# A change to a kernel

A Trainium2 kernel in Tile for eight cores. Each change is traced through the code before it is run; then its result is given, and at the end why.

## The inputs

From the reference program:

~~~python
kernel_name = 'mk_seq_preln_d1_jaxref_r8_8ba3ef'
~~~

The reference program's inputs, by name, type and shape, before any split over the cores:

~~~text
L0_attn_x: bfloat16 [4, 1024, 128]
L0_attn_Wq: bfloat16 [128, 128]
L0_attn_bq: bfloat16 [128]
L0_attn_Wk: bfloat16 [128, 128]
L0_attn_bk: bfloat16 [128]
L0_attn_Wv: bfloat16 [128, 128]
L0_attn_bv: bfloat16 [128]
L0_attn_Wo: bfloat16 [128, 128]
L0_attn_bo: bfloat16 [128]
L0_ffn_Wg: bfloat16 [128, 8]
L0_ffn_Ws1: bfloat16 [128, 256]
L0_ffn_Ws3: bfloat16 [128, 256]
L0_ffn_Ws2: bfloat16 [256, 128]
L0_ffn_We1: bfloat16 [8, 128, 256]
L0_ffn_We3: bfloat16 [8, 128, 256]
L0_ffn_We2: bfloat16 [8, 256, 128]
~~~

## The kernel

This version passes the check below.

~~~python
from contextlib import ExitStack
import ml_dtypes
import numpy as np
from concourse import bass, mybir
BF = mybir.dt.bfloat16
FH = mybir.dt.float16
F32 = mybir.dt.float32
ACT = mybir.ActivationFunctionType
ALU = mybir.AluOpType
ENG = mybir.EngineType
EPS = 1e-5
H, NS = 16, 4
MASKED = -60000.0
SCALE = 1.0 / float(np.sqrt(8.0))
def input_shard_spec():
    return {"L0_attn_x": (("core_a", "core_b"), None, None)}
def kernel(tc, ins, outs):
    nc = tc.nc
    out = outs[0]
    x = ins["L0_attn_x"]
    pid = nc.partition_id()
    par = nc.snap(pid & 1)
    k = np.arange(128)[:, None]
    i = np.arange(64)[None, :]
    masks = np.stack([np.where(k <= 2 * i + p, 0.0, MASKED) for p in range(2)], 0).astype(np.float16)
    mask_d = nc.inline_tensor(masks, name="causal_masks")
    hm = np.zeros((128, H, 128), np.float16)
    for h in range(H):
        hm[8 * h : 8 * h + 8, h, :] = 1.0
    hm_d = nc.inline_tensor(hm, name="head_masks")
    eyes = np.stack([np.eye(128, dtype=ml_dtypes.bfloat16).view(np.float16), np.eye(128, dtype=np.float16)], 1)
    id_d = nc.inline_tensor(eyes, name="idents_bf_fh")
    sel = np.zeros((8, 8, 128), np.float16)
    for e in range(8):
        sel[e, e, :] = 1.0
    sel_d = nc.inline_tensor(sel, name="expert_sel")
    with ExitStack() as st:
        cp = st.enter_context(tc.sbuf_pool(name="const", bufs=1))
        wk = st.enter_context(tc.sbuf_pool(name="work", bufs=2))
        pp = st.enter_context(tc.sbuf_pool(name="probs", bufs=8))
        sm = st.enter_context(tc.sbuf_pool(name="small", bufs=4))
        ff = st.enter_context(tc.sbuf_pool(name="ffn", bufs=4))
        psS = st.enter_context(tc.psum_pool(name="psS", bufs=2))
        psA = st.enter_context(tc.psum_pool(name="psA", bufs=1))
        fb = st.enter_context(tc.sbuf_pool(name="ffnb", bufs=18))
        tl = st.enter_context(tc.sbuf_pool(name="tail", bufs=10))
        psH = st.enter_context(tc.psum_pool(name="psH", bufs=2))
        x_sb = cp.tile([128, 8, 128], BF, name="x_sb")
        xv = x[0].rearrange("(s p) d -> p s d", p=128)
        idents = cp.tile([128, 2, 128], FH, name="idents")
        ident, idh = idents[:, 0, :].bitcast(BF), idents[:, 1, :]
        wraw = cp.tile([128, 4, 128], BF, name="wraw")
        bqk = cp.tile([128, 2], BF, name="bqk")
        hmask = cp.tile([128, H, 128], FH, name="hmask")
        bvo = cp.tile([128, 2, 128], BF, name="bvo")
        cmask = cp.tile([128, 64], FH, name="cmask")
        xq = cp.tile([128, NS, 128], BF, name="xq")
        wg = cp.tile([128, 8], BF, name="wg")
        esel = cp.tile([8, 8, 128], FH, name="esel")
        w1 = cp.tile([128, 9, 256], BF, name="w1")
        w3 = cp.tile([128, 9, 256], BF, name="w3")
        w2 = cp.tile([128, 9, 2, 128], BF, name="w2")
        def attn_in(nm):
            return ins["L0_attn_" + nm]
        def ffn_in(nm):
            return ins["L0_ffn_" + nm]
        nc.sync.dma_start(out=x_sb[:, 0:2, :], in_=xv[:, 0:2, :])
        nc.scalar.dma_start(out=idents[:], in_=id_d[:, :, :])
        nc.sync.dma_start(out=wraw[:, 0, :], in_=attn_in("Wq")[:, :])
        nc.scalar.dma_start(out=wraw[:, 1, :], in_=attn_in("Wk")[:, :])
        nc.sync.dma_start(out=hmask[:, 0:8, :], in_=hm_d[:, 0:8, :])
        nc.sync.dma_start(out=bqk[:, 0:1], in_=attn_in("bq")[:, None])
        nc.sync.dma_start(out=bqk[:, 1:2], in_=attn_in("bk")[:, None])
        nc.gpsimd.dma_start(out=cmask[:], in_=mask_d[bass.ds(par, 1), :, :].rearrange("o k i -> (o k) i"))
        nc.sync.dma_start(out=x_sb[:, 2:4, :], in_=xv[:, 2:4, :])
        nc.sync.dma_start(out=wraw[:, 2, :], in_=attn_in("Wv")[:, :])
        nc.sync.dma_start(out=bvo[:, 0, :], in_=attn_in("bv")[None, :].to_broadcast([128, 128]))
        nc.sync.dma_start(out=hmask[:, 8:16, :], in_=hm_d[:, 8:16, :])
        nc.sync.dma_start(out=x_sb[:, 4:8, :], in_=xv[:, 4:8, :])
        nc.sync.dma_start(out=wraw[:, 3, :], in_=attn_in("Wo")[:, :])
        nc.sync.dma_start(out=bvo[:, 1, :], in_=attn_in("bo")[None, :].to_broadcast([128, 128]))
        nc.gpsimd.dma_start(
            out=xq[:], in_=x[0].rearrange("(j p t) d -> p j t d", p=128, t=2)[:, :, bass.ds(par, 1), :].rearrange("p j t d -> p j (t d)")
        )
        nc.sync.dma_start(out=wg[:], in_=ffn_in("Wg")[:, :])
        nc.sync.dma_start(out=esel[:], in_=sel_d[:, :, :])
        nc.sync.dma_start(out=w1[:, 8, :], in_=ffn_in("Ws1")[:, :])
        nc.sync.dma_start(out=w3[:, 8, :], in_=ffn_in("Ws3")[:, :])
        nc.sync.dma_start(out=w2[:, 8], in_=ffn_in("Ws2").rearrange("(c f) d -> f c d", f=128))
        nc.sync.dma_start(out=w1[:, 0:8, :], in_=ffn_in("We1").rearrange("e d f -> d e f"))
        nc.sync.dma_start(out=w3[:, 0:8, :], in_=ffn_in("We3").rearrange("e d f -> d e f"))
        for c in range(2):
            nc.sync.dma_start(out=w2[:, 0:8, c, :], in_=ffn_in("We2").rearrange("e (c f) d -> c f e d", f=128)[c])
        nhalf = cp.tile([128, 8], F32, name="nhalf")
        vaug = cp.tile([128, 8, H, 9], BF, name="vaug")
        bqkf = cp.tile([128, 2], F32, name="bqkf")
        idf = cp.tile([128, 128], F32, name="idf")
        wT = cp.tile([128, 3, 128], BF, name="wT")
        woT = cp.tile([128, 128], F32, name="woT")
        epst = cp.tile([128, 1], F32, name="epst")
        xn = cp.tile([128, 8, 128], FH, name="xn")
        xT = cp.tile([128, 8, 128], FH, name="xT")
        kT = cp.tile([128, 8, 128], FH, name="kT")
        qm = [cp.tile([128, H, 128], FH, name=f"qm{j}") for j in range(NS)]
        mv = cp.tile([128, 8, 2], F32, name="mv")
        rstd = cp.tile([128, 8], F32, name="rstd")
        xb = cp.tile([128, NS, 128], F32, name="xb")
        osb = [cp.tile([128, 128], BF, name=f"osb{j}") for j in range(NS)]
        every = [cp.tile([128, 8, 128], BF, name=f"every{j}") for j in range(NS)]
        xTq = xT[:].rearrange("p s t -> p (s t)").rearrange("p (j i t) -> p j i t", j=NS, t=2)
        sched = tc.manual_schedule(engines={ENG.PE, ENG.Activation, ENG.DVE, ENG.Pool})
        st.enter_context(sched)
        qs = {}
        def bn(src, mvt):
            stt = sm.tile([128, 6], F32, name="bnst")
            nc.vector.bn_stats(stt[:], src)
            nc.vector.bn_aggr(mvt, stt[:])
        def p_stats(j):
            stt = sm.tile([128, 2, 6], F32, name="bnst2")
            for n in range(2):
                nc.vector.bn_stats(stt[:, n, :], x_sb[:, 2 * j + n, :])
            for n in range(2):
                nc.vector.bn_aggr(mv[:, 2 * j + n, :], stt[:, n, :])
        def p_rstd_pool(j):
            sl = slice(2 * j, 2 * j + 2)
            ve = sm.tile([128, 2], F32, name="ve")
            nc.vector.tensor_scalar_add(ve[:], mv[:, sl, 1], EPS)
            nc.gpsimd.tensor_tensor(rstd[:, sl], ve[:], nhalf[:, 0:2], ALU.pow)
        def p_xn(j, eng):
            for s in (2 * j, 2 * j + 1):
                eng.tensor_scalar(xn[:, s, :], x_sb[:, s, :], mv[:, s, 0:1], rstd[:, s : s + 1], ALU.subtract, ALU.mult)
        def p_xT_mm(j):
            pt = psH.tile([128, 2, 128], FH, tag="hg", name="pt")
            for s in (2 * j, 2 * j + 1):
                nc.tensor.transpose(pt[:, s - 2 * j, :], xn[:, s, :], idh)
            return pt
        def p_xT_cp(j, pt):
            nc.vector.tensor_copy(xT[:, 2 * j : 2 * j + 2, :], pt[:])
        def p_qk_mm(j):
            pk = psH.tile([128, 512], F32, tag="hg", name="pk")
            nc.tensor.matmul(pk[:, 0:128], wT[:, 0, :], xTq[:, j, :, bass.ds(par, 1)], start=True, stop=True)
            nc.tensor.matmul(pk[:, 256:512], wT[:, 1, :], xT[:, 2 * j : 2 * j + 2, :], start=True, stop=True)
            return pk
        def p_qk_cp(j, pk):
            q = wk.tile([128, 128], FH, name="q")
            qs[j] = q
            nc.vector.tensor_scalar_add(q[:], pk[:, 0:128], bqkf[:, 0:1])
            kp = pk[:, 256:512].rearrange("p (s t) -> p s t", s=2)
            kt = kT[:, 2 * j : 2 * j + 2, :]
            if j == 0:
                nc.scalar.activation(kt, kp, ACT.Identity, bias=bqkf[:, 1:2])
            else:
                nc.vector.tensor_scalar_add(kt, kp, bqkf[:, 1:2])
        def p_qm(j, eng, h0, n):
            eng.tensor_tensor(qm[j][:, h0 : h0 + n, :], qs[j][:].unsqueeze(1).to_broadcast([128, n, 128]), hmask[:, h0 : h0 + n, :], ALU.mult)
        def p_v_mm(j):
            pv_ = psH.tile([128, 2, 128], F32, tag="hg", name="pvp")
            for s in (2 * j, 2 * j + 1):
                nc.tensor.matmul(pv_[:, s - 2 * j, :], xT[:, s, :], wT[:, 2, :], start=True, stop=True)
            return pv_
        def p_v_cp(j, pv_):
            for s in (2 * j, 2 * j + 1):
                nc.vector.tensor_tensor(
                    vaug[:, s, :, 0:8],
                    pv_[:, s - 2 * j, :].rearrange("p (h d) -> p h d", h=H),
                    bvo[:, 0, :].rearrange("p (h d) -> p h d", h=H),
                    ALU.add,
                )
        def p_wT_mm(n):
            pw = psH.tile([128, 128], BF, tag="hg", name="pw")
            nc.tensor.transpose(pw[:], wraw[:, n, :], ident)
            return pw
        def p_wT_cp(n, pw):
            nc.vector.tensor_copy(woT[:] if n == 3 else wT[:, n, :], pw[:])
        units = []
        for j in range(NS):
            order = [2 * j, 2 * j + 1] + list(range(2 * j))
            for kb in order:
                if kb == 2 * j + 1:
                    units.append((j, kb, list(range(16)), 64))
                else:
                    units.append((j, kb, list(range(8)), 0))
                    units.append((j, kb, list(range(8, 16)), 0))
        n_u = len(units)
        s_tiles, p_tiles, pv_t = {}, {}, {}
        last_of = {j: max(u for u in range(n_u) if units[u][0] == j) for j in range(NS)}
        pv_left = {j: sum(len(un[2]) for un in units if un[0] == j) for j in range(NS)}
        pv_first = {j: True for j in range(NS)}
        def e_qk(u):
            j, kb, heads, c0 = units[u]
            n = len(heads)
            s = psS.tile([128, 1024], F32, tag="S", name="S")
            s_tiles[u] = s
            for g in range(2):
                hs = heads[g * n // 2 : (g + 1) * n // 2]
                m = kb >= 2 * j
                nc.tensor.matmul(
                    s[:, 512 * g : 512 * (g + 1)], kT[:, kb, :], qm[j][:, hs[0] : hs[-1] + 1, c0:128], start=True, stop=not m
                )
                if m:
                    sv = s[:, 512 * g : 512 * (g + 1)].rearrange("p (h q) -> p h q", h=n // 2)[:, :, 0:64]
                    nc.tensor.matmul(sv, idh, cmask[:].unsqueeze(1).to_broadcast([128, n // 2, 64]), start=False, stop=True)
        def e_exp(u):
            j, kb, heads, c0 = units[u]
            n, w = len(heads), 128 - c0
            p = pp.tile([128, n, w], BF, tag="P", name="P")
            p_tiles[u] = p
            nc.scalar.activation(p[:], s_tiles.pop(u)[:].rearrange("p (h q) -> p h q", h=n), ACT.Exp, scale=SCALE)
        def e_pv(u):
            j, kb, heads, c0 = units[u]
            if j not in pv_t:
                pv_t[j] = psA.tile([128, H, 9], F32, tag="pv", name="pv")
            p = p_tiles.pop(u)
            for a, h in enumerate(heads):
                pv_left[j] -= 1
                nc.tensor.matmul(
                    pv_t[j][c0:128, h, :], p[:, a, :], vaug[:, kb, h, :], start=pv_first[j], stop=pv_left[j] == 0, skip_group_check=True
                )
                pv_first[j] = False
        x1s, x2Ts, ys = {}, {}, {}
        def misc(shape, dt, name):
            return psA.tile(shape, dt, tag="misc", name=name)
        def g_post(j):
            pv = pv_t[j]
            rl = sm.tile([128, H], F32, name="rl")
            nc.vector.reciprocal(rl[:], pv[:, :, 8])
            a = wk.tile([128, H, 8], F32, name="a")
            nc.vector.tensor_tensor(a[:], pv[:, :, 0:8], rl[:].unsqueeze(2).to_broadcast([128, H, 8]), ALU.mult)
            yield
            pt = misc([128, 128], F32, "pat")
            nc.tensor.transpose(pt[:], a[:].rearrange("p h d -> p (h d)"), idf[:])
            yield
            aT = wk.tile([128, 128], F32, name="aT")
            nc.vector.tensor_copy(aT[:], pt[:])
            po = misc([128, 128], F32, "po")
            nc.tensor.matmul(po[:], aT[:], woT[:], start=True, stop=True)
            yield
            x1 = wk.tile([128, 128], F32, name="x1")
            x1s[j] = x1
            nc.vector.tensor_tensor(x1[:], po[:], xb[:, j, :], ALU.add)
            mv2 = sm.tile([128, 2], F32, name="mv2")
            bn(x1[:], mv2[:])
            ve = sm.tile([128, 1], F32, name="ve2")
            nc.vector.tensor_scalar_add(ve[:], mv2[:, 1:2], EPS)
            r2 = sm.tile([128, 1], F32, name="r2")
            nc.gpsimd.tensor_tensor(r2[:], ve[:], nhalf[:, 0:1], ALU.pow)
            yield
            xn2 = wk.tile([128, 128], FH, name="xn2")
            nc.vector.tensor_scalar(xn2[:], x1[:], mv2[:, 0:1], r2[:], ALU.subtract, ALU.mult)
            pt2 = misc([128, 128], FH, "pt2")
            nc.tensor.transpose(pt2[:], xn2[:], idh)
            yield
            x2T = wk.tile([128, 9, 128], FH, name="x2T")
            x2Ts[j] = x2T
            nc.vector.tensor_copy(x2T[:, 8, :], pt2[:])
            pg = misc([128, 8], F32, "pg")
            pgs[j] = pg
            nc.tensor.matmul(pg[:], x2T[:, 8, :], wg[:], start=True, stop=True)
            yield
        pgs = {}
        def e_gate(j):
            th = sm.tile([128, 8], F32, name="th")
            nc.scalar.activation(th[:], pgs[j][:], ACT.Tanh, scale=0.5)
            return th
        def e_topk(th):
            g = sm.tile([128, 8], F32, name="g")
            nc.vector.tensor_scalar(g[:], th[:], 0.5, 0.5, ALU.mult, ALU.add)
            m8 = sm.tile([128, 8], F32, name="m8")
            nc.vector.max(m8[:], g[:])
            den = sm.tile([128, 1], F32, name="den")
            nc.vector.memset(m8[:, 2:8], -1.0)
            nc.vector.tensor_tensor(den[:], m8[:, 0:1], m8[:, 1:2], ALU.add)
            rest = sm.tile([128, 8], F32, name="rest")
            nc.vector.match_replace(rest[:], m8[:], g[:], 0.0)
            rden = sm.tile([128, 1], F32, name="rden")
            nc.vector.reciprocal(rden[:], den[:])
            seln = sm.tile([128, 8], F32, name="seln")
            nc.vector.tensor_tensor(seln[:], g[:], rest[:], ALU.subtract)
            wgt = sm.tile([128, 8], FH, name="wgt")
            nc.vector.tensor_scalar(wgt[:], seln[:], rden[:], None, ALU.mult)
            return wgt
        def e_wgt_mm(wgt):
            pwt = misc([8, 128], FH, "pwt")
            nc.tensor.transpose(pwt[:], wgt[:], idh)
            return pwt
        def e_wgt_cp(pwt):
            wgT = sm.tile([8, 128], FH, name="wgT")
            nc.vector.tensor_copy(wgT[:], pwt[:])
            return wgT
        def e_wx_mm(wgT, c):
            pb = psH.tile([128, 4, 128], F32, tag="hg", name="pb")
            for e in range(4):
                nc.tensor.matmul(pb[:, e, :], esel[:, 4 * c + e, :], wgT[:], start=True, stop=True)
            return pb
        def e_wx(j, pb, c):
            x2T = x2Ts[j]
            nc.vector.tensor_tensor(x2T[:, 4 * c : 4 * c + 4, :], pb[:], x2T[:, 8, :].unsqueeze(1).to_broadcast([128, 4, 128]), ALU.mult)
        def g_route(j):
            th = e_gate(j)
            yield
            pwt = e_wgt_mm(e_topk(th))
            yield
            wgT = e_wgt_cp(pwt)
            pb = e_wx_mm(wgT, 0)
            yield
            e_wx(j, pb, 0)
            pb = e_wx_mm(wgT, 1)
            yield
            e_wx(j, pb, 1)
        def mm_h(o, j, e):
            for f in range(2):
                nc.tensor.matmul(o[:, f, :], w1[:, e, 128 * f : 128 * f + 128], x2Ts[j][:, 8, :], start=True, stop=True)
        def mm_g(o, j, e):
            for f in range(2):
                nc.tensor.matmul(o[:, f, :], w3[:, e, 128 * f : 128 * f + 128], x2Ts[j][:, e, :], start=True, stop=True)
        def mm_y(j, b, e, first, last):
            for f in range(2):
                nc.tensor.matmul(ys[j][:], b[:, f, :], w2[:, e, f, :], start=first and f == 0, stop=last and f == 1)
        ORDER = (8, 0, 1, 2, 3, 4, 5, 6, 7)
        prods = {}
        def f_mm(j, e):
            hg = psH.tile([128, 2, 2, 128], F32, tag="hg", name="hg")
            mm_h(hg[:, 0], j, e)
            mm_g(hg[:, 1], j, e)
            return hg
        def f_tanh(hg):
            t = ff.tile([128, 2, 128], BF, name="t")
            nc.scalar.activation(t[:], hg[:, 0], ACT.Tanh, scale=0.5)
            return t
        def f_prod(j, e, hg, t):
            a = ff.tile([128, 2, 128], BF, name="fa")
            nc.vector.scalar_tensor_tensor(a[:], t[:], 1.0, hg[:, 0], ALU.add, ALU.mult)
            b = fb.tile([128, 2, 128], BF, name="fb")
            nc.vector.tensor_tensor(b[:], a[:], hg[:, 1], ALU.mult)
            prods[j, e] = b[:]
        def e_out(j, k):
            nc.vector.scalar_tensor_tensor(osb[j][:], ys[j][:], k, x1s[j][:], ALU.mult, ALU.add)
        def wide_h(s, j, es):
            for n, e in enumerate(es):
                mm_h(s[:, n], j, e)
        def wide_g(s, j, es):
            for n, e in enumerate(es):
                mm_g(s[:, n], j, e)
        def wide_silu(h, es):
            a = tl.tile([128, len(es), 2, 128], BF, tag="tsilu", name="tsilu")
            nc.scalar.activation(a[:], h[:, 0 : len(es)], ACT.Silu)
            return a
        def wide_prod(a, g, j, es, k):
            b = tl.tile([128, len(es), 2, 128], BF, tag="tprod", name="tprod")
            nc.vector.scalar_tensor_tensor(b[:], a[:], k, g[:, 0 : len(es)], ALU.mult, ALU.mult)
            for n, e in enumerate(es):
                prods[j, e] = b[:, n]
        def wide_tile():
            s = psS.tile([128, 2, 2, 2, 128], F32, tag="S", name="S")
            return s[:, 0], s[:, 1]
        def tail(j, jp, left):
            jobs = [left[n : n + 2] for n in range(0, len(left), 2)]
            post = g_post(j)
            def job(es):
                h, g = wide_tile()
                wide_h(h, jp, es)
                wide_g(g, jp, es)
                return es, g, wide_silu(h, es)
            def job_end(es, g, a):
                wide_prod(a, g, jp, es, 2.0)
            next(post)
            live = [job(es) for es in jobs[:2]]
            next(post)
            next(post)
            next(post)
            for jb in live:
                job_end(*jb)
            live = [job(es) for es in jobs[2:]]
            next(post)
            for jb in live:
                job_end(*jb)
            next(post)
            th = e_gate(j)
            hg = psH.tile([128, 2, 1, 2, 128], F32, tag="hg", name="hg8")
            mm_h(hg[:, 0, 0], j, 8)
            mm_g(hg[:, 1, 0], j, 8)
            pairs = [[0, 1], [2, 3], [4, 5], [6, 7]]
            silu = [None] * 4
            h_t, g_t = [None] * 4, [None] * 4
            a8 = wide_silu(hg[:, 0], [8])
            for n in range(2):
                h_t[n], g_t[n] = wide_tile()
                wide_h(h_t[n], j, pairs[n])
                silu[n] = wide_silu(h_t[n], pairs[n])
            if jp is not None:
                ys[jp] = psA.tile([128, 128], F32, tag="pv", name="y_prev")
                for e in ORDER:
                    mm_y(jp, prods[jp, e], e, e == 8, e == 7)
            wgt = e_topk(th)
            pwt = e_wgt_mm(wgt)
            e_out(jp, 1.0 / 6.0)
            send(jp)
            wide_prod(a8, hg[:, 1], j, [8], 1.0)
            wgT = e_wgt_cp(pwt)
            for c in range(2):
                e_wx(j, e_wx_mm(wgT, c), c)
            h_t[2] = psA.tile([128, 2, 2, 128], F32, tag="pv", name="h45")[:]
            wide_h(h_t[2], j, pairs[2])
            silu[2] = wide_silu(h_t[2], pairs[2])
            ys[j] = misc([128, 128], F32, "y")
            mm_y(j, prods[j, 8], 8, True, False)
            for n in range(4):
                if n == 2:
                    g_t[2] = psH.tile([128, 2, 2, 128], F32, tag="hg", name="g45")[:]
                wide_g(g_t[n], j, pairs[n])
                wide_prod(silu[n], g_t[n], j, pairs[n], 1.0)
                if n == 0:
                    h_t[3], g_t[3] = wide_tile()
                    wide_h(h_t[3], j, pairs[3])
                    silu[3] = wide_silu(h_t[3], pairs[3])
                if n > 0:
                    for e in pairs[n - 1]:
                        mm_y(j, prods[j, e], e, False, False)
            for e in pairs[3]:
                mm_y(j, prods[j, e], e, False, e == 7)
            e_out(j, 1.0 / 3.0)
        ov = out.rearrange("b (j p t) d -> j p b t d", j=NS, t=2)
        def send(j):
            inc = cc.remote_dma_broadcast_einops(every[j][:], osb[j][:], remote_sem=cc.sems[j], repeat="R p f -> S p R f")
            cc.wait_inc(cc.sems[j], inc, acquire=[every[j][:]])
            nc.sync.dma_start(out=ov[j], in_=every[j][:].rearrange("p (b t) d -> p b t d", t=2))
        cc = st.enter_context(tc.collective(replica_groups=[list(range(8))], shared_outs=[e[:] for e in every], sems=NS))
        warm = cp.tile([128, 512], FH, name="warm")
        nc.vector.memset(warm[:], 0.0)
        nc.vector.memset(epst[:], EPS)
        nc.gpsimd.memset(nhalf[:], -0.5)
        nc.gpsimd.memset(vaug[:, :, :, 8:9], 1.0)
        nc.gpsimd.tensor_copy(idf[:], ident)
        wps = psA.tile([128, 512], F32, tag="misc", name="wps")
        def warm_up(n):
            for _ in range(n):
                nc.tensor.matmul(wps[:], warm[:, 0:128], warm[:], start=True, stop=True)
        warm_up(3)
        p_stats(0)
        sd = sm.tile([128, 2], F32, name="sd")
        nc.scalar.activation(sd[:], mv[:, 0:2, 1], ACT.Sqrt, bias=epst[:])
        nc.vector.reciprocal(rstd[:, 0:2], sd[:])
        pw = psH.tile([128, 2, 128], BF, tag="hg", name="pwqk")
        for n in range(2):
            nc.tensor.transpose(pw[:, n, :], wraw[:, n, :], ident)
        warm_up(1)
        nc.scalar.copy(wT[:, 0:2, :], pw[:])
        nc.scalar.preload_act_table(ACT.Exp)
        p_xn(0, nc.vector)
        pt = p_xT_mm(0)
        warm_up(1)
        p_xT_cp(0, pt)
        p_stats(1)
        p_rstd_pool(1)
        nc.vector.tensor_copy(bqkf[:], bqk[:])
        pk = p_qk_mm(0)
        warm_up(2)
        p_qk_cp(0, pk)
        p_qm(0, nc.vector, 0, 4)
        p_qm(0, nc.vector, 4, 4)
        e_qk(0)
        p_qm(0, nc.vector, 8, 8)
        p_xn(1, nc.vector)
        e_qk(1)
        pw = p_wT_mm(2)
        pt = p_xT_mm(1)
        p_wT_cp(2, pw)
        p_xT_cp(1, pt)
        pk = p_qk_mm(1)
        pvp = p_v_mm(0)
        p_qk_cp(1, pk)
        p_qm(1, nc.vector, 0, 4)
        p_qm(1, nc.vector, 4, 4)
        p_v_cp(0, pvp)
        def g_prologue():
            p_stats(2)
            p_rstd_pool(2)
            p_qm(1, nc.vector, 8, 8)
            pw = p_wT_mm(3)
            yield
            p_wT_cp(3, pw)
            p_xn(2, nc.vector)
            pvp = p_v_mm(1)
            nc.gpsimd.tensor_tensor(xb[:], xq[:], bvo[:, 1, :].unsqueeze(1).to_broadcast([128, NS, 128]), ALU.add)
            yield
            p_v_cp(1, pvp)
            pt = p_xT_mm(2)
            yield
            p_xT_cp(2, pt)
            pk = p_qk_mm(2)
            p_stats(3)
            p_rstd_pool(3)
            yield
            p_qk_cp(2, pk)
            pvp = p_v_mm(2)
            p_qm(2, nc.gpsimd, 0, 4)
            yield
            p_qm(2, nc.gpsimd, 4, 4)
            p_v_cp(2, pvp)
            p_xn(3, nc.vector)
            pt = p_xT_mm(3)
            yield
            p_qm(2, nc.gpsimd, 8, 4)
            p_xT_cp(3, pt)
            pk = p_qk_mm(3)
            yield
            p_qm(2, nc.gpsimd, 12, 4)
            p_qk_cp(3, pk)
            pvp = p_v_mm(3)
            yield
            p_v_cp(3, pvp)
            for g in range(0, H, 4):
                p_qm(3, nc.gpsimd, g, 4)
                yield
        pros, posts = [g_prologue()], []
        def step(queue):
            while queue:
                if next(queue[0], "end") != "end":
                    return True
                queue.pop(0)
            return False
        todo = []
        def g_slot_post(j):
            yield from g_post(j)
            yield from g_route(j)
            todo.extend((j, e) for e in ORDER)
        RATE = [1 + (u % 3 == 0) for u in range(n_u)]
        pend_pv, flight, y_jobs = [], [], []
        for u in range(n_u):
            e_exp(u)
            ts = [(j, e, hg, f_tanh(hg)) for j, e, hg in flight]
            if 2 <= u + 1 < n_u:
                e_qk(u + 1)
            fresh = any(w >= 0 and units[w][0] != units[u][0] for w in (u - 1, u - 2))
            pend_pv.append((u + (2 if fresh or u < 8 else 1), u))
            for dl, v in sorted(pend_pv):
                if dl <= u:
                    e_pv(v)
                    pend_pv.remove((dl, v))
                    if pv_left[units[v][0]] == 0 and units[v][0] < NS - 1:
                        posts.append(g_slot_post(units[v][0]))
                        next(posts[-1])
            if y_jobs:
                j = y_jobs[0]
                if j not in ys:
                    ys[j] = misc([128, 128], F32, "y")
                    for e in ORDER[:5]:
                        mm_y(j, prods[j, e], e, e == 8, False)
                else:
                    for e in ORDER[5:]:
                        mm_y(j, prods[j, e], e, False, e == 7)
                    e_out(j, 1.0 / 6.0)
                    send(j)
                    y_jobs.pop(0)
            else:
                step(posts)
            for j, e, hg, t in ts:
                f_prod(j, e, hg, t)
                if e == 7:
                    y_jobs.append(j)
            step(pros)
            flight = []
            for _ in range(RATE[u] if u < n_u - 1 else 0):
                if todo:
                    j, e = todo.pop(0)
                    flight.append((j, e, f_mm(j, e)))
        nc.scalar.preload_act_table_set("silu_and_others")
        for dl, v in sorted(pend_pv):
            e_pv(v)
        assert not posts and not y_jobs and all(j == NS - 2 for j, e in todo), (len(posts), y_jobs, todo)
        tail(NS - 1, NS - 2, [e for j, e in todo])
        send(NS - 1)
~~~

## The check

Each version is built for the chip and then run in the instruction-level simulator with its race detector on. The run must end, and the outputs must be finite and agree with the reference within bounds. A version can fail by a data race, a semaphore race, a deadlock, NaN or inf, wrong values, a read of memory that it has not written, or a refusal by the build. The simulator fills memory that was never written with NaN and refuses most reads of bytes that still belong to an earlier tile. Tile gives a tile its slot at its first write; tiles of one tag take their slots in the order in which the code first writes them, while other ready work may be reordered; a deadlock over slots is found when the kernel is built. The race detector takes semaphore waits and drains, with what follows from them, as order. Queue order serves between TensorE's matmuls and transposes, except in the row-tile case below; on another engine it does not order a compute instruction's write after an earlier compute instruction's read, whatever the distance. It also counts as data races, when nothing orders them, two engines on one PSUM bank and 32-partition quadrant, reads included; two matmuls from different row tiles of one tiling mode into one bank and quadrant; and two Pool instructions in which different Q7 cores both read or both write the same 16 partitions, the cores being counted from each operand's start partition. A wait on an engine's compute instruction covers its earlier compute instructions. Most reads of SBUF or PSUM bytes last written under another tensor's name are refused, padding included.

## Change 1, to the kernel above

~~~diff
--- before.py
+++ after.py
@@ -18,8 +18,8 @@
     nc = tc.nc
     out = outs[0]
     x = ins["L0_attn_x"]
-    pid = nc.partition_id()
-    par = nc.snap(pid & 1)
+    par = nc.gpsimd.partition_id() & 1
+    par_pe = {}
     k = np.arange(128)[:, None]
     i = np.arange(64)[None, :]
     masks = np.stack([np.where(k <= 2 * i + p, 0.0, MASKED) for p in range(2)], 0).astype(np.float16)
@@ -138,7 +138,7 @@
             nc.vector.tensor_copy(xT[:, 2 * j : 2 * j + 2, :], pt[:])
         def p_qk_mm(j):
             pk = psH.tile([128, 512], F32, tag="hg", name="pk")
-            nc.tensor.matmul(pk[:, 0:128], wT[:, 0, :], xTq[:, j, :, bass.ds(par, 1)], start=True, stop=True)
+            nc.tensor.matmul(pk[:, 0:128], wT[:, 0, :], xTq[:, j, :, bass.ds(par_pe[0], 1)], start=True, stop=True)
             nc.tensor.matmul(pk[:, 256:512], wT[:, 1, :], xT[:, 2 * j : 2 * j + 2, :], start=True, stop=True)
             return pk
         def p_qk_cp(j, pk):
@@ -220,93 +220,100 @@
         x1s, x2Ts, ys = {}, {}, {}
         def misc(shape, dt, name):
             return psA.tile(shape, dt, tag="misc", name=name)
-        def g_post(j):
+        attn = {}
+        def normalise(j):
             pv = pv_t[j]
             rl = sm.tile([128, H], F32, name="rl")
-            nc.vector.reciprocal(rl[:], pv[:, :, 8])
             a = wk.tile([128, H, 8], F32, name="a")
-            nc.vector.tensor_tensor(a[:], pv[:, :, 0:8], rl[:].unsqueeze(2).to_broadcast([128, H, 8]), ALU.mult)
-            yield
+            attn[j] = a
+            return [
+                lambda: nc.vector.reciprocal(rl[:], pv[:, :, 8]),
+                lambda: nc.vector.tensor_tensor(a[:], pv[:, :, 0:8], rl[:].unsqueeze(2).to_broadcast([128, H, 8]), ALU.mult),
+            ]
+        def g_post(j):
+            a = attn[j]
+            yield []
             pt = misc([128, 128], F32, "pat")
             nc.tensor.transpose(pt[:], a[:].rearrange("p h d -> p (h d)"), idf[:])
-            yield
+            yield None
             aT = wk.tile([128, 128], F32, name="aT")
-            nc.vector.tensor_copy(aT[:], pt[:])
+            yield [lambda: nc.vector.tensor_copy(aT[:], pt[:])]
             po = misc([128, 128], F32, "po")
             nc.tensor.matmul(po[:], aT[:], woT[:], start=True, stop=True)
-            yield
+            yield None
             x1 = wk.tile([128, 128], F32, name="x1")
             x1s[j] = x1
-            nc.vector.tensor_tensor(x1[:], po[:], xb[:, j, :], ALU.add)
             mv2 = sm.tile([128, 2], F32, name="mv2")
-            bn(x1[:], mv2[:])
+            stt = sm.tile([128, 6], F32, name="bnst")
             ve = sm.tile([128, 1], F32, name="ve2")
-            nc.vector.tensor_scalar_add(ve[:], mv2[:, 1:2], EPS)
+            yield [
+                lambda: nc.vector.tensor_tensor(x1[:], po[:], xb[:, j, :], ALU.add),
+                lambda: nc.vector.bn_stats(stt[:], x1[:]),
+                lambda: nc.vector.bn_aggr(mv2[:], stt[:]),
+                lambda: nc.vector.tensor_scalar_add(ve[:], mv2[:, 1:2], EPS),
+            ]
             r2 = sm.tile([128, 1], F32, name="r2")
             nc.gpsimd.tensor_tensor(r2[:], ve[:], nhalf[:, 0:1], ALU.pow)
-            yield
+            yield None
             xn2 = wk.tile([128, 128], FH, name="xn2")
-            nc.vector.tensor_scalar(xn2[:], x1[:], mv2[:, 0:1], r2[:], ALU.subtract, ALU.mult)
+            yield [lambda: nc.vector.tensor_scalar(xn2[:], x1[:], mv2[:, 0:1], r2[:], ALU.subtract, ALU.mult)]
             pt2 = misc([128, 128], FH, "pt2")
             nc.tensor.transpose(pt2[:], xn2[:], idh)
-            yield
+            yield None
             x2T = wk.tile([128, 9, 128], FH, name="x2T")
             x2Ts[j] = x2T
-            nc.vector.tensor_copy(x2T[:, 8, :], pt2[:])
+            yield [lambda: nc.vector.tensor_copy(x2T[:, 8, :], pt2[:])]
             pg = misc([128, 8], F32, "pg")
             pgs[j] = pg
             nc.tensor.matmul(pg[:], x2T[:, 8, :], wg[:], start=True, stop=True)
-            yield
-        pgs = {}
+            yield None
+        pgs, ths = {}, {}
         def e_gate(j):
-            th = sm.tile([128, 8], F32, name="th")
-            nc.scalar.activation(th[:], pgs[j][:], ACT.Tanh, scale=0.5)
-            return th
-        def e_topk(th):
+            ths[j] = sm.tile([128, 8], F32, name="th")
+            nc.scalar.activation(ths[j][:], pgs.pop(j)[:], ACT.Tanh, scale=0.5)
+        def topk(th):
             g = sm.tile([128, 8], F32, name="g")
-            nc.vector.tensor_scalar(g[:], th[:], 0.5, 0.5, ALU.mult, ALU.add)
             m8 = sm.tile([128, 8], F32, name="m8")
-            nc.vector.max(m8[:], g[:])
             den = sm.tile([128, 1], F32, name="den")
-            nc.vector.memset(m8[:, 2:8], -1.0)
-            nc.vector.tensor_tensor(den[:], m8[:, 0:1], m8[:, 1:2], ALU.add)
             rest = sm.tile([128, 8], F32, name="rest")
-            nc.vector.match_replace(rest[:], m8[:], g[:], 0.0)
             rden = sm.tile([128, 1], F32, name="rden")
-            nc.vector.reciprocal(rden[:], den[:])
             seln = sm.tile([128, 8], F32, name="seln")
-            nc.vector.tensor_tensor(seln[:], g[:], rest[:], ALU.subtract)
             wgt = sm.tile([128, 8], FH, name="wgt")
-            nc.vector.tensor_scalar(wgt[:], seln[:], rden[:], None, ALU.mult)
-            return wgt
-        def e_wgt_mm(wgt):
+            return wgt, [
+                lambda: nc.vector.tensor_scalar(g[:], th[:], 0.5, 0.5, ALU.mult, ALU.add),
+                lambda: nc.vector.max(m8[:], g[:]),
+                lambda: nc.vector.memset(m8[:, 2:8], -1.0),
+                lambda: nc.vector.tensor_tensor(den[:], m8[:, 0:1], m8[:, 1:2], ALU.add),
+                lambda: nc.vector.match_replace(rest[:], m8[:], g[:], 0.0),
+                lambda: nc.vector.reciprocal(rden[:], den[:]),
+                lambda: nc.vector.tensor_tensor(seln[:], g[:], rest[:], ALU.subtract),
+                lambda: nc.vector.tensor_scalar(wgt[:], seln[:], rden[:], None, ALU.mult),
+            ]
+        def g_route(j):
+            wgt, ops = topk(ths[j])
+            yield ops
             pwt = misc([8, 128], FH, "pwt")
             nc.tensor.transpose(pwt[:], wgt[:], idh)
-            return pwt
-        def e_wgt_cp(pwt):
+            yield None
             wgT = sm.tile([8, 128], FH, name="wgT")
-            nc.vector.tensor_copy(wgT[:], pwt[:])
-            return wgT
-        def e_wx_mm(wgT, c):
-            pb = psH.tile([128, 4, 128], F32, tag="hg", name="pb")
-            for e in range(4):
-                nc.tensor.matmul(pb[:, e, :], esel[:, 4 * c + e, :], wgT[:], start=True, stop=True)
-            return pb
-        def e_wx(j, pb, c):
+            yield [lambda: nc.vector.tensor_copy(wgT[:], pwt[:])]
             x2T = x2Ts[j]
-            nc.vector.tensor_tensor(x2T[:, 4 * c : 4 * c + 4, :], pb[:], x2T[:, 8, :].unsqueeze(1).to_broadcast([128, 4, 128]), ALU.mult)
-        def g_route(j):
-            th = e_gate(j)
-            yield
-            pwt = e_wgt_mm(e_topk(th))
-            yield
-            wgT = e_wgt_cp(pwt)
-            pb = e_wx_mm(wgT, 0)
-            yield
-            e_wx(j, pb, 0)
-            pb = e_wx_mm(wgT, 1)
-            yield
-            e_wx(j, pb, 1)
+            for c in range(2):
+                pb = misc([128, 4, 128], F32, "pb")
+                for e in range(4):
+                    nc.tensor.matmul(pb[:, e, :], esel[:, 4 * c + e, :], wgT[:], start=True, stop=True)
+                yield None
+                yield [
+                    lambda pb=pb, c=c: nc.vector.tensor_tensor(
+                        x2T[:, 4 * c : 4 * c + 4, :], pb[:], x2T[:, 8, :].unsqueeze(1).to_broadcast([128, 4, 128]), ALU.mult
+                    )
+                ]
+                todo.extend((j, e) for e in range(4 * c, 4 * c + 4))
+            yield None
+        def run(gen):
+            for r in gen:
+                for op in r or ():
+                    op()
         def mm_h(o, j, e):
             for f in range(2):
                 nc.tensor.matmul(o[:, f, :], w1[:, e, 128 * f : 128 * f + 128], x2Ts[j][:, 8, :], start=True, stop=True)
@@ -318,6 +325,7 @@
                 nc.tensor.matmul(ys[j][:], b[:, f, :], w2[:, e, f, :], start=first and f == 0, stop=last and f == 1)
         ORDER = (8, 0, 1, 2, 3, 4, 5, 6, 7)
         prods = {}
+        y_done = []
         def f_mm(j, e):
             hg = psH.tile([128, 2, 2, 128], F32, tag="hg", name="hg")
             mm_h(hg[:, 0], j, e)
@@ -329,10 +337,24 @@
             return t
         def f_prod(j, e, hg, t):
             a = ff.tile([128, 2, 128], BF, name="fa")
-            nc.vector.scalar_tensor_tensor(a[:], t[:], 1.0, hg[:, 0], ALU.add, ALU.mult)
             b = fb.tile([128, 2, 128], BF, name="fb")
-            nc.vector.tensor_tensor(b[:], a[:], hg[:, 1], ALU.mult)
             prods[j, e] = b[:]
+            return [
+                lambda: nc.vector.scalar_tensor_tensor(a[:], t[:], 1.0, hg[:, 0], ALU.add, ALU.mult),
+                lambda: nc.vector.tensor_tensor(b[:], a[:], hg[:, 1], ALU.mult),
+            ]
+        def y_part(last):
+            return (8, 0, 1, 2, 3) if last == 3 else (4, 5, 6, 7)
+        def y_begin(j, last):
+            ys[j] = misc([128, 128], F32, "y")
+            es = y_part(last)
+            for e in es:
+                mm_y(j, prods[j, e], e, e == es[0], e == es[-1])
+        def y_end(j, last):
+            nxt = osb[j] if last == 7 else wk.tile([128, 128], F32, name="x1y")
+            nc.vector.scalar_tensor_tensor(nxt[:], ys[j][:], 1.0 / 6.0, x1s[j][:], ALU.mult, ALU.add)
+            x1s[j] = nxt
+            y_done.append((j, last))
         def e_out(j, k):
             nc.vector.scalar_tensor_tensor(osb[j][:], ys[j][:], k, x1s[j][:], ALU.mult, ALU.add)
         def wide_h(s, j, es):
@@ -355,7 +377,13 @@
             return s[:, 0], s[:, 1]
         def tail(j, jp, left):
             jobs = [left[n : n + 2] for n in range(0, len(left), 2)]
+            for op in normalise(j):
+                op()
             post = g_post(j)
+            def stage():
+                for op in next(post):
+                    op()
+                next(post)
             def job(es):
                 h, g = wide_tile()
                 wide_h(h, jp, es)
@@ -363,19 +391,22 @@
                 return es, g, wide_silu(h, es)
             def job_end(es, g, a):
                 wide_prod(a, g, jp, es, 2.0)
-            next(post)
+            stage()
             live = [job(es) for es in jobs[:2]]
-            next(post)
-            next(post)
-            next(post)
+            stage()
+            stage()
             for jb in live:
                 job_end(*jb)
-            live = [job(es) for es in jobs[2:]]
-            next(post)
-            for jb in live:
+            live = [job(es) for es in jobs[2:4]]
+            stage()
+            for jb in live[:1]:
                 job_end(*jb)
-            next(post)
-            th = e_gate(j)
+            stage()
+            for jb in live[1:]:
+                job_end(*jb)
+            assert len(jobs) <= 4 and left[-1] == 7
+            rest = [e for e in ORDER if e in (4, 5, 6, 7) or (jp, 3) not in y_done]
+            e_gate(j)
             hg = psH.tile([128, 2, 1, 2, 128], F32, tag="hg", name="hg8")
             mm_h(hg[:, 0, 0], j, 8)
             mm_g(hg[:, 1, 0], j, 8)
@@ -387,18 +418,17 @@
                 h_t[n], g_t[n] = wide_tile()
                 wide_h(h_t[n], j, pairs[n])
                 silu[n] = wide_silu(h_t[n], pairs[n])
-            if jp is not None:
-                ys[jp] = psA.tile([128, 128], F32, tag="pv", name="y_prev")
-                for e in ORDER:
-                    mm_y(jp, prods[jp, e], e, e == 8, e == 7)
-            wgt = e_topk(th)
-            pwt = e_wgt_mm(wgt)
+            route = g_route(j)
+            for op in next(route):
+                op()
+            next(route)
+            ys[jp] = psA.tile([128, 128], F32, tag="pv", name="y_prev")
+            for e in rest:
+                mm_y(jp, prods[jp, e], e, e == rest[0], e == 7)
+            wide_prod(a8, hg[:, 1], j, [8], 1.0)
+            run(route)
             e_out(jp, 1.0 / 6.0)
             send(jp)
-            wide_prod(a8, hg[:, 1], j, [8], 1.0)
-            wgT = e_wgt_cp(pwt)
-            for c in range(2):
-                e_wx(j, e_wx_mm(wgT, c), c)
             h_t[2] = psA.tile([128, 2, 2, 128], F32, tag="pv", name="h45")[:]
             wide_h(h_t[2], j, pairs[2])
             silu[2] = wide_silu(h_t[2], pairs[2])
@@ -432,10 +462,12 @@
         nc.gpsimd.memset(vaug[:, :, :, 8:9], 1.0)
         nc.gpsimd.tensor_copy(idf[:], ident)
         wps = psA.tile([128, 512], F32, tag="misc", name="wps")
-        def warm_up(n):
+        def warm_up(n, w=512):
             for _ in range(n):
-                nc.tensor.matmul(wps[:], warm[:, 0:128], warm[:], start=True, stop=True)
-        warm_up(3)
+                nc.tensor.matmul(wps[:, 0:w], warm[:, 0:128], warm[:, 0:w], start=True, stop=True)
+        warm_up(4)
+        par_pe[0] = nc.tensor.partition_id() & 1
+        warm_up(1)
         p_stats(0)
         sd = sm.tile([128, 2], F32, name="sd")
         nc.scalar.activation(sd[:], mv[:, 0:2, 1], ACT.Sqrt, bias=epst[:])
@@ -443,18 +475,18 @@
         pw = psH.tile([128, 2, 128], BF, tag="hg", name="pwqk")
         for n in range(2):
             nc.tensor.transpose(pw[:, n, :], wraw[:, n, :], ident)
-        warm_up(1)
+            warm_up(3, 128)
         nc.scalar.copy(wT[:, 0:2, :], pw[:])
         nc.scalar.preload_act_table(ACT.Exp)
         p_xn(0, nc.vector)
         pt = p_xT_mm(0)
-        warm_up(1)
+        warm_up(4, 128)
         p_xT_cp(0, pt)
         p_stats(1)
         p_rstd_pool(1)
         nc.vector.tensor_copy(bqkf[:], bqk[:])
         pk = p_qk_mm(0)
-        warm_up(2)
+        warm_up(4)
         p_qk_cp(0, pk)
         p_qm(0, nc.vector, 0, 4)
         p_qm(0, nc.vector, 4, 4)
@@ -475,98 +507,115 @@
         def g_prologue():
             p_stats(2)
             p_rstd_pool(2)
-            p_qm(1, nc.vector, 8, 8)
+            yield [lambda: p_qm(1, nc.vector, 8, 8)]
             pw = p_wT_mm(3)
-            yield
-            p_wT_cp(3, pw)
-            p_xn(2, nc.vector)
+            yield None
+            yield [lambda: p_wT_cp(3, pw), lambda: p_xn(2, nc.vector)]
             pvp = p_v_mm(1)
             nc.gpsimd.tensor_tensor(xb[:], xq[:], bvo[:, 1, :].unsqueeze(1).to_broadcast([128, NS, 128]), ALU.add)
-            yield
-            p_v_cp(1, pvp)
+            yield None
+            yield [lambda: p_v_cp(1, pvp)]
             pt = p_xT_mm(2)
-            yield
-            p_xT_cp(2, pt)
+            yield None
+            yield [lambda: p_xT_cp(2, pt), lambda: p_stats(3), lambda: p_rstd_pool(3)]
             pk = p_qk_mm(2)
-            p_stats(3)
-            p_rstd_pool(3)
-            yield
-            p_qk_cp(2, pk)
+            yield None
+            yield [lambda: p_qk_cp(2, pk)]
+            p_qm(2, nc.gpsimd, 0, 4)
             pvp = p_v_mm(2)
-            p_qm(2, nc.gpsimd, 0, 4)
-            yield
+            yield None
             p_qm(2, nc.gpsimd, 4, 4)
-            p_v_cp(2, pvp)
-            p_xn(3, nc.vector)
+            yield [lambda: p_v_cp(2, pvp), lambda: p_xn(3, nc.vector)]
             pt = p_xT_mm(3)
-            yield
+            yield None
             p_qm(2, nc.gpsimd, 8, 4)
-            p_xT_cp(3, pt)
+            yield [lambda: p_xT_cp(3, pt)]
             pk = p_qk_mm(3)
-            yield
+            yield None
             p_qm(2, nc.gpsimd, 12, 4)
-            p_qk_cp(3, pk)
+            yield [lambda: p_qk_cp(3, pk)]
             pvp = p_v_mm(3)
-            yield
-            p_v_cp(3, pvp)
+            yield None
+            yield [lambda: p_v_cp(3, pvp)]
             for g in range(0, H, 4):
                 p_qm(3, nc.gpsimd, g, 4)
-                yield
-        pros, posts = [g_prologue()], []
-        def step(queue):
-            while queue:
-                if next(queue[0], "end") != "end":
-                    return True
-                queue.pop(0)
-            return False
+                yield None
+                yield []
+            yield None
         todo = []
         def g_slot_post(j):
             yield from g_post(j)
+            todo.append((j, 8))
             yield from g_route(j)
-            todo.extend((j, e) for e in ORDER)
-        RATE = [1 + (u % 3 == 0) for u in range(n_u)]
-        pend_pv, flight, y_jobs = [], [], []
+        def resume(queue):
+            while queue:
+                r = next(queue[0], "end")
+                if r != "end":
+                    return r
+                queue.pop(0)
+            return None
+        def weave(streams):
+            streams = [list(x) for x in streams if x]
+            while streams:
+                for x in streams:
+                    x.pop(0)()
+                streams = [x for x in streams if x]
+        pros, posts = [g_prologue()], []
+        pend_pv, flight, cooked, y_jobs, y_live, phase = [], [], [], [], None, "dve"
         for u in range(n_u):
             e_exp(u)
-            ts = [(j, e, hg, f_tanh(hg)) for j, e, hg in flight]
+            ready = cooked
+            cooked = [(j, e, hg, f_tanh(hg)) for j, e, hg in flight]
+            for j in list(pgs):
+                e_gate(j)
             if 2 <= u + 1 < n_u:
                 e_qk(u + 1)
             fresh = any(w >= 0 and units[w][0] != units[u][0] for w in (u - 1, u - 2))
             pend_pv.append((u + (2 if fresh or u < 8 else 1), u))
+            streams = []
             for dl, v in sorted(pend_pv):
                 if dl <= u:
                     e_pv(v)
                     pend_pv.remove((dl, v))
                     if pv_left[units[v][0]] == 0 and units[v][0] < NS - 1:
+                        streams.append(normalise(units[v][0]))
                         posts.append(g_slot_post(units[v][0]))
-                        next(posts[-1])
+            if y_live:
+                streams.append([lambda: y_end(*y_live)])
+            if phase == "dve" and posts:
+                streams.append(resume(posts))
+                phase = "pe" if posts else "dve"
+            done = []
+            for j, e, hg, t in ready:
+                streams.append(f_prod(j, e, hg, t))
+                if e in (3, 7):
+                    done.append((j, e))
+            streams.append(resume(pros))
+            weave(streams)
+            if y_live and y_live[1] == 7:
+                send(y_live[0])
+            y_live = None
             if y_jobs:
-                j = y_jobs[0]
-                if j not in ys:
-                    ys[j] = misc([128, 128], F32, "y")
-                    for e in ORDER[:5]:
-                        mm_y(j, prods[j, e], e, e == 8, False)
-                else:
-                    for e in ORDER[5:]:
-                        mm_y(j, prods[j, e], e, False, e == 7)
-                    e_out(j, 1.0 / 6.0)
-                    send(j)
-                    y_jobs.pop(0)
-            else:
-                step(posts)
-            for j, e, hg, t in ts:
-                f_prod(j, e, hg, t)
-                if e == 7:
-                    y_jobs.append(j)
-            step(pros)
+                y_live = y_jobs.pop(0)
+                y_begin(*y_live)
+            elif phase == "pe":
+                resume(posts)
+                phase = "dve"
+            resume(pros)
+            y_jobs.extend(done)
             flight = []
-            for _ in range(RATE[u] if u < n_u - 1 else 0):
-                if todo:
-                    j, e = todo.pop(0)
-                    flight.append((j, e, f_mm(j, e)))
+            if todo and u < n_u - 2:
+                j, e = todo.pop(0)
+                flight.append((j, e, f_mm(j, e)))
         nc.scalar.preload_act_table_set("silu_and_others")
         for dl, v in sorted(pend_pv):
             e_pv(v)
-        assert not posts and not y_jobs and all(j == NS - 2 for j, e in todo), (len(posts), y_jobs, todo)
+        assert not flight
+        for j, e, hg, t in cooked:
+            for op in f_prod(j, e, hg, t):
+                op()
+        if y_live:
+            y_end(*y_live)
+        assert not posts and all(j == NS - 2 for j, e in todo), (len(posts), y_jobs, todo)
         tail(NS - 1, NS - 2, [e for j, e in todo])
         send(NS - 1)
~~~

### Trace

1. Hunks in order.
 - `par` becomes a Pool-engine value. `par_pe[0]` is a PE value, used in `p_qk_mm`.
 - `normalise`, `g_post`, `topk`, `g_route`: DVE work is returned as lambdas. `pb` moves from psH tag "hg" to psA tag "misc" (one slot).
 - `f_prod` returns lambdas. `y_begin`/`y_end` split y into (8,0..3) and (4..7), with a new wk tile `x1y`.
 - `tail` gets `stage()`, `rest`, and `e_out`/`send(jp)` after `run(route)`.
 - Warm-ups change count and width on `wps`. `g_prologue` alternates DVE lists and PE parts.
 - The main loop adds `cooked`, `phase` and `weave`, with one f_mm per slot.

2. Partition id. `par` feeds only the `cmask` and `xq` loads, both `nc.gpsimd.dma_start`, so a Pool register suffices. `par_pe[0]` is set after `warm_up(4)`, before `p_qk_mm(0)`, and feeds only PE matmuls. `& 1` bounds the index to 0..1 on the size-2 axis. Neither value is snapped; no printed line rewrites a register by hand. How the builder keeps it is not printed, so a small doubt remains.

3. Units: j=0 is u 0-2, j=1 is 3-9, j=2 is 10-20, j=3 is 21-35; n_u=36. `normalise` now runs in `weave`, after the whole e_pv loop. Could e_pv of j+1 take the single "pv" slot first? Last PVs: u=2 has deadline 4, u=9 has 10, u=20 has 21. First PVs of the next j: 5, 12, 23. They never share a slot, so `normalise(j)` is emitted before `pv_t[j+1]` is first written.

4. Prologue and tag "hg" (2 slots). PE tiles: slot 0 pw, 1 pvp(1), 2 pt(2), 3 pk(2), 4 pvp(2), 5 pt(3), 6 pk(3), 7 pvp(3). Each is copied in the next slot's weave, the last in slot 8. The lambdas capture rebinding names `pt`, `pk`, `pvp`; does one run after rebinding? `weave(streams)` precedes the second `resume(pros)`, so each sees its own tile. `p_qm(2, nc.gpsimd, 0, 4)` comes after the yield holding `p_qk_cp(2, pk)`, so `qs[2]` exists. qm[2] is complete in slot 7, before `e_qk(10)` in slot 9. qm[3] is complete in slot 11, before `e_qk(21)` in slot 20. The vaug blocks of v_cp(1) come in slot 2, first used in slot 5.

5. Posts, j=0. Slot 4: normalise, [] then pt; 5: aT, po; 6: x1 group, r2; 7: xn2, pt2; 8: x2T, pg; 9: e_gate at the top, todo gets (0,8), topk, pwt, f(0,8). Slot 10: wgT, pb0. Slot 11: multiply, todo gets 0..3, pb1, f(0,0). Slot 12: multiply, todo gets 4..7, f(0,1). The first f_mm is in slot 9, after the prologue's last hg use in slot 8.

6. The hg life is longer: f_mm ends slot u, tanh is at u+1, products in the weave of u+2. A third f_mm at the end of u+2 comes after that weave, so two slots hold steadily. `t` needs two of its four buffers.

7. Tag "misc", one slot, shared by post, pb and y. Slot 13: pt(1); 14: po, f(0,3); 15: r2; 16: pt2, products of (0,3), so y_jobs gets (0,3). Slot 17: x2T copy reads pt2, then `y_begin` takes misc; phase stays "pe". Slot 18: `y_end` in the weave, then pg(1), f(0,7). Slot 19: e_gate(1) reads pg before pwt. Slot 20: pb0, products of (0,7). Slot 21: pb0 is read, `y_begin(0,7)`. Slot 22: y_end, send(0), then pb1, f(1,0). Every misc tile's last reader is emitted before the next first write. The held phase is what closes the doubt.

8. j=1 and j=2. Slot 23: f(1,1), todo already has 4..7. Slot 24: pt(2); 26: x1[2]; 27: pt2, products (1,3); 28: x2T[2], y_begin(1,3); 29: y_end, pg, f(1,7); 30: gate, pwt, f(2,8); 31: pb0, products (1,7); 32: y_begin(1,7); 33: y_end, send(1), pb1, f(2,0); 34: second multiply, todo gets 4..7; 35: products (2,0), the generator ends. Two-buffer wk tags: x1[2] at 26 needs x1[0], last read by y_end in 18. x2T[2] at 28 needs x2T[0], last read by f(0,7) in 18. `x1y` of j=0 ends in 22, before its second reuse. The fb ring of 18: tile 19 is (2,8) in slot 32; (0,8) was read in 17.

9. End state: flight empty, cooked empty, y_live None, y_jobs empty, posts empty. The assert no longer tests y_jobs, but nothing is lost. todo is (2,1)..(2,7): seven entries, jobs [1,2],[3,4],[5,6],[7]. `len(jobs) <= 4 and left[-1] == 7` holds. (2,3) is not in y_done, so `rest` is all of ORDER.

10. Values. `y_begin` starts on es[0] and stops on es[-1]. The first `y_end` gives x1 + y/6 into F32 `x1y`, the second adds the other part into `osb`. The factor 2 of (tanh+1)·h matches 1/6. Each group has stopped before the next start=True in its bank, so the bits rule in the Trainium skill's PSUM page (a first matmul clears the bank's bits) hurts no open group: y and pb are never open together.

11. Tail slots. S tiles: jobs 1,2 are released by `job_end` before jobs 3,4 are created; both of those are ended before h_t[0], h_t[1]. x1[3] needs x1[1] (read in 29); x2T[3] needs x2T[1] (read by f(1,7) in 29). pwt follows e_gate's read of pg. `y_prev` takes pv after normalise(3). `run(route)` does wgT, pb0, multiply, pb1, multiply, with `pb=pb, c=c` bound. e_out(2) reads y_prev before h45 takes pv. ys[3] takes misc after pb1's multiply. hg8 and g45 fit two hg slots. tprod makes 4+1+4=9 tiles of 10.

12. Operands and order. No Pool op gains PSUM. Each DVE op has at most one PSUM tensor. Weaving only reorders independent DVE ops; reads after writes inside a stream keep order and Tile sets the waits. `match_replace` stays after the m8 memset. Warm-ups write `wps` only, in misc, before slot 4.

13. Weighing. No slot cycle, stale name or lost product was found. The riskiest new access is `pb` and y sharing the single misc slot; it is closed by `elif phase == "pe"`, which keeps y and post tiles apart. The remaining doubt is the unsnapped per-engine partition id. The forecast is a pass.

Verdict before the run: it passes the check (chance of passing: 88 in 100).

### Result

The version passed the check.

## Why change 1 passed

A near version deadlocked:

~~~text
concourse.bass_interp.DeadlockException: Deadlock detected!
Tile y_913 (needed by I-914, InstMatmult from kernel.py::320) is waiting for a slot of tag 'misc' of pool 'psA' (bufs=1); all of that tag's slots are held by pb_886.
If the tiles on a line above must be live at the same time, raise bufs= for their tag or give some of them another tag.
Core 0, ins I-915, InstMatmult from kernel.py::320 deadlocked waiting for instruction I-914, InstMatmult from kernel.py::320 to start in instruction I-915
Core 0, ins I-916, InstMatmult from kernel.py::320 deadlocked waiting for instruction I-915, InstMatmult from kernel.py::320 to start in instruction I-916
[cut]
~~~

From that version to this one (the hunks that bear on the fault; 6 others are left out):

~~~diff
--- before.py
+++ after.py
@@ -338,4 +344,16 @@
                 lambda: nc.vector.tensor_tensor(b[:], a[:], hg[:, 1], ALU.mult),
             ]
+        def y_part(last):
+            return (8, 0, 1, 2, 3) if last == 3 else (4, 5, 6, 7)
+        def y_begin(j, last):
+            ys[j] = misc([128, 128], F32, "y")
+            es = y_part(last)
+            for e in es:
+                mm_y(j, prods[j, e], e, e == es[0], e == es[-1])
+        def y_end(j, last):
+            nxt = osb[j] if last == 7 else wk.tile([128, 128], F32, name="x1y")
+            nc.vector.scalar_tensor_tensor(nxt[:], ys[j][:], 1.0 / 6.0, x1s[j][:], ALU.mult, ALU.add)
+            x1s[j] = nxt
+            y_done.append((j, last))
         def e_out(j, k):
             nc.vector.scalar_tensor_tensor(osb[j][:], ys[j][:], k, x1s[j][:], ALU.mult, ALU.add)
@@ -541,5 +562,5 @@
                 streams = [x for x in streams if x]
         pros, posts = [g_prologue()], []
-        pend_pv, flight, cooked, y_jobs = [], [], [], []
+        pend_pv, flight, cooked, y_jobs, y_live, phase = [], [], [], [], None, "dve"
         for u in range(n_u):
             e_exp(u)
@@ -558,35 +579,27 @@
                     pend_pv.remove((dl, v))
                     if pv_left[units[v][0]] == 0 and units[v][0] < NS - 1:
+                        streams.append(normalise(units[v][0]))
                         posts.append(g_slot_post(units[v][0]))
-                        first = True
-            free = not y_jobs
-            if y_jobs:
-                j = y_jobs[0]
-                if j not in ys:
-                    ys[j] = misc([128, 128], F32, "y")
-                    for e in ORDER[:5]:
-                        mm_y(j, prods[j, e], e, e == 8, False)
-                else:
-                    for e in ORDER[5:]:
-                        mm_y(j, prods[j, e], e, False, e == 7)
-                    streams.append([lambda j=j: e_out(j, 1.0 / 6.0)])
-            elif posts:
-                r = resume(posts)
-                streams.append(r)
+            if y_live:
+                streams.append([lambda: y_end(*y_live)])
+            if phase == "dve" and posts:
+                streams.append(resume(posts))
+                phase = "pe" if posts else "dve"
             done = []
             for j, e, hg, t in ready:
                 streams.append(f_prod(j, e, hg, t))
-                if e == 7:
-                    done.append(j)
+                if e in (3, 7):
+                    done.append((j, e))
             streams.append(resume(pros))
             weave(streams)
-            if free:
-                if posts:
-                    resume(posts)
-            elif y_jobs[0] in ys and len(streams) and ys.get(y_jobs[0]) and (y_jobs[0], "half") in prods:
-                send(y_jobs[0])
-                y_jobs.pop(0)
-            else:
-                prods[y_jobs[0], "half"] = True
+            if y_live and y_live[1] == 7:
+                send(y_live[0])
+            y_live = None
+            if y_jobs:
+                y_live = y_jobs.pop(0)
+                y_begin(*y_live)
+            elif phase == "pe":
+                resume(posts)
+                phase = "dve"
             resume(pros)
             y_jobs.extend(done)
~~~

The tight spot is the single psA "misc" slot, shared by y and the post tiles. A misc tile gives the slot up only after its last use, and under `manual_schedule` its reader must not stand, on its own engine, behind an instruction that needs the next tile.

In the near version, once `y_jobs` was non-empty the branch `ys[j] = misc([128, 128], F32, "y")` ran before `weave`, and `elif posts:` skipped the generator holding pb's multiply. The y matmuls then came ahead of the only reader of `pb_886` in the code, and on DVE `e_out`, which waits for y, stood ahead of that reader. The message says this: `y_913` waits for the slot held by `pb_886`. By recount the likely pair is j=0's y against j=1's second pb (not run slot by slot).

Here `if phase == "dve" and posts:` resumes the reader whatever `y_jobs` holds, `weave(streams)` emits it, and only then does `y_begin(*y_live)` take the slot. `elif phase == "pe":` holds the next post tile back one slot. `y_end` is woven before that tile is written. In slot 21 pb's first half is multiplied and then y(0,7) begins; in slot 22 `y_end` runs and then the second pb is written. Splitting y into two groups lets each finish before misc is needed again. The rule comes from the message and the stated slot behaviour.

On a chip. No chip run of this version is shown, and a pass in the simulator leaves that open.

The trace in hindsight. The forecast was right. Step 7 decided it: each misc tile's last reader precedes the next first write in slots 17, 18, 21 and 22, and the recount agrees.

Step 8 is false in "before its second reuse": `x1y` is created only for (0,3) and (1,3), two tiles in two buffers, so it is never reused.

Step 13 credits only `elif phase == "pe"`. The reader's safety also needs the DVE resume, freed from `y_jobs`, and here `y_begin` is placed after `weave`; step 7 does trace that order.

Step 2 left the unsnapped partition id to unprinted builder code; the pass settles it for the build and simulator.

To carry over. When several kinds of work share a one-buffer PSUM tag in a hand-ordered loop, check at every branch that the current tile's reader is emitted before the next tile's first write, particularly where a pending job makes the loop skip the generator that holds that reader.
